# A change to a kernel

A Trainium2 kernel in raw Bass. Each change is traced through the code before it is run; then its result is given, and at the end why.

## The inputs

From the reference program:

~~~python
kernel_name = 'mk_gnn_resnorm_d2_gnn_r8_616a2f'
~~~

The reference program's inputs, by name, type and shape:

~~~text
x: float32 [12500, 16]
src: int32 [400000]
dst: int32 [400000]
edge_attr_3: float32 [400000, 3]
edge_attr_48: float32 [400000, 48]
L0_gnn_fc0_w1: float32 [48, 48]
L0_gnn_fc0_b1: float32 [48]
L0_gnn_fc0_w2: float32 [48, 320]
L0_gnn_fc0_b2: float32 [320]
L0_gnn_fc1_w1: float32 [48, 48]
L0_gnn_fc1_b1: float32 [48]
L0_gnn_fc1_w2: float32 [48, 320]
L0_gnn_fc1_b2: float32 [320]
L0_gnn_bn0_gs: float32 [16]
L0_gnn_bn0_bs: float32 [16]
L0_gnn_bn0_gv: float32 [4]
L0_gnn_bn1_gs: float32 [16]
L0_gnn_bn1_bs: float32 [16]
L1_gnn_W1: float32 [16, 64]
L1_gnn_b1: float32 [64]
L1_gnn_W2: float32 [64, 64]
L1_gnn_b2: float32 [64]
L1_gnn_W3: float32 [64, 16]
L1_gnn_b3: float32 [16]
~~~

## The kernel

This version passes the check below. Parts that the changes do not touch are left out, as marked.

~~~python
from contextlib import ExitStack
import concourse.bass as bass
from concourse import mybir
F32 = mybir.dt.float32
I32 = mybir.dt.int32
ALU = mybir.AluOpType
ACT = mybir.ActivationFunctionType
AX = mybir.AxisListType
N = 12500
E = 400000
P = 128
T = 5
R = 5
GE = P * T
NG = E // GE
ROUNDS = NG // R
W = 32
NP, NA = 125, 100
NS, NV, NC = 16, 4, 3
FE = 48
WN = NS * NS + NS * NV
FT = NS + NV * NC
# ... lines 23 to 28 stand in the diff
EPS = 1e-5
def at_least(eng, sem, value):
    if not isinstance(value, int) or value > 0:
        eng.wait_ge(sem, value)
def exists(g):
    return not isinstance(g, int) or 0 <= g < NG
# ... lines 35 to 42 left out
def group(s, j, off=0):
    return s * R + (j + off), (j + off) % R, s + ((j + off) // R + 1)
# ... lines 45 to 49 left out
    def sb(self, name, shape, dt=F32):
        return self.stack.enter_context(self.nc.sbuf_tensor(f"{self.stage}_{name}", shape, dt))
    def banks(self):
        return [self.stack.enter_context(self.nc.psum_tensor(f"{self.stage}_bank{i}", [P, 512], F32)) for i in range(8)]
    def sem(self, name):
        self.sems.append(self.nc.alloc_semaphore(f"{self.stage}_{name}"))
        return self.sems[-1]
# ... lines 57 to 61 left out
def linker(eng, sem):
    count = [0]
    def link(ins):
        count[0] += 1
        ins.then_inc(sem, 1)
        eng.wait_ge(sem, count[0])
    return link
def prepare(nc, d, k):
    with Scope(nc, "prep") as c:
# ... lines 71 to 80 left out
        low = c.sb("low", [NP, R])
# ... lines 82 to 89 left out
        loads, made, cleared, tables_zero = (c.sem(x) for x in ("loads", "made", "cleared", "tables_zero"))
# ... lines 91 to 94 left out
        w1_cleared = c.sem("w1_cleared")
        GP = NG // NP
        assert GP == R
        with nc.Block() as block:
            @block.sync
# ... lines 100 to 106 stand in the diff
                for acc, f in zip(d["acc"], ACC_F):
                    for table in acc:
                        sp.dma_start(table.rearrange("(p a) f -> p (a f)", p=P), zeros[:, 0:ACC_ROWS // P * f]).then_inc(tables_zero, 16)
                sp.wait_ge(bases, 1)
                sp.dma_start(d["base_f"].rearrange("o (q j) -> (o q) j", q=NP), basef[:, :]).then_inc(bases_out, 16)
                sp.dma_start(d["base_i"].rearrange("o (q j) -> (o q) j", q=NP), basei[:, :]).then_inc(bases_out, 16)
                sp.wait_ge(bases_out, 32)
                sp.dma_start(k["base"][:, :], d["base_f"].partition_broadcast(P).rearrange("q o g -> q (o g)")).then_inc(bases_in, 16)
                sp.dma_start(k["base_i"][:, :], d["base_i"]).then_inc(bases_in, 16)
                sp.wait_ge(units, 1)
                sp.dma_start(d["units"].rearrange("g p c -> (g p c)").rearrange("(q e) -> q e", q=NP), sq[:, :]).then_inc(units_out, 16)
                sp.wait_ge(bases_in, 32)
                sp.wait_ge(consts, 16 * len(k["loads"]))
                sp.wait_ge(tables_zero, 16 * sum(len(a) for a in d["acc"]))
# ... lines 121 to 128 stand in the diff
                nc.gpsimd.iota(pidx[:, :], [[0, 1]], base=0, channel_multiplier=1).then_inc(made, 1)
# ... lines 130 to 140 stand in the diff
                v.wait_ge(loads, 16)
                dst_g = dst_nat[:, :].rearrange("q (j e) -> q j e", j=R)
                link(nc.vector.tensor_copy(first[:, :], dst_g[:, :, 0]))
                link(nc.vector.tensor_scalar(basef[:, :], first[:, :], float(N - W), None, ALU.min))
                link(nc.vector.tensor_copy(basei[:, :], basef[:, :]))
                v.sem_inc(bases, 1)
# ... lines 147 to 152 left out
                nc.vector.tensor_reduce(bad[:, :], over[:, :], AX.X, ALU.add).then_inc(bad_ready, 1)
                v.wait_ge(ev_in, 16)
                link(nc.vector.tensor_tensor(sq[:, :], ev[:, :], ev[:, :], ALU.mult))
                nc.vector.tensor_reduce(norm[:, :], sq[:, :].rearrange("q (e c) -> q e c", c=NC), AX.X, ALU.add).then_inc(squares, 1)
                v.wait_ge(norms, 1)
                link(nc.vector.tensor_scalar(rnorm[:, :], rnorm[:, :], 1e-12, None, ALU.add))
# ... lines 159 to 171 stand in the diff
                link(nc.vector.tensor_scalar(k["flag"][:, :], ps[0][0:1, 0:1], 1.0, None, ALU.min))
            @block.scalar
            def _(act):
                act.wait_ge(squares, 1)
                nc.scalar.activation(rnorm[:, :], norm[:, :], ACT.Sqrt).then_inc(norms, 1)
# ... lines 177 to 183 stand in the diff
    table = d["between"] if second else d["x"]
# ... lines 185 to 197 stand in the diff
        dst_q = c.sb("dst_q", [P, R, 2 * P], I32)
# ... lines 199 to 223 stand in the diff
        x_ready = c.sem("x_ready")
        rows_in = [c.sem(f"rows_in{i}") for i in range(R)]
        w_made = c.sem("w_made")
        w_used = c.sem("w_used")
        sums = c.sem("sums")
        dots = c.sem("dots")
        x_full = c.sem("x_full")
# ... lines 231 to 239 stand in the diff
        tot_ready = c.sem("tot_ready")
        landed = [c.sem(f"landed{t}") for t in range(T)]
        landings = c.sem("landings")
        refills = c.sem("refills")
        asked = c.sem("asked")
        with nc.Block() as block:
            @block.sync
            def _(sp):
                def step(s, j):
                    g, slot, turn = group(s, j)
                    if windowed:
                        base = sp.value_load(k["base_i"][0:1, bass.ds(g, 1)], min_val=0, max_val=N - W)
                    if not windowed:
                        at_least(sp, w_used, (g - R + 1) * T)
                    at_least(sp, h_made, g - R + 1)
                    at_least(sp, same_ready, g - R + 1)
                    at_least(sp, idx_ready, g - R + 1)
                    at_least(sp, msg_ready, g - R + 1)
                    if windowed:
# ... lines 259 to 265 stand in the diff
                        sp.dma_start(dst_q[0:W, slot, P:2 * P], d["dst_rows"][one, 4:5, :].rearrange("o t e -> (o t) e")
                                     .to_broadcast([W, P])).then_inc(loaded[slot], 16)
                        sp.dma_start(win[:, slot, :], table[bass.ds(base, W), :]
                                     .unsqueeze(0).to_broadcast([4, W, row])).then_inc(loaded[slot], 16)
                    else:
                        sp.dma_start(dst_col[:, slot, :], d["dst_cols"][one].rearrange("o p t -> (o p) t")).then_inc(loaded[slot], 16)
                    sp.dma_start(src_row[:, slot, :], d["src_rows"][one].rearrange("o t e -> o (t e)")
# ... lines 273 to 285 stand in the diff
                        return
                    pool.wait_ge(loaded[slot], 16 * nloads * turn)
                    at_least(pool, w_used, (g - R + 1) * T)
                    pool.sem_inc(asked, 1)
# ... lines 290 to 293 left out
                def step(s, j):
                    g, slot, turn = group(s, j)
                    if not windowed:
                        gather(s, j, 1)
                    pool.wait_ge(tot_ready, g + 1)
                    pool.wait_ge(idx_ready, g + 1)
                    for t in range(T):
                        if not isinstance(g, int) or g > 0:
# ... lines 302 to 308 stand in the diff
                for t in range(T):
                    pool.wait_ge(landed[t], 16 * NG)
            @block.tensor
            def _(pe):
                def front(s, j, off):
                    g, slot, turn = group(s, j, off)
                    if not exists(g):
# ... lines 316 to 327 stand in the diff
                                         start=True, stop=True)
                        nc.tensor.matmul(mix_ps[:, 4 * row:5 * row], hot_t[:, slot, P:2 * P], win[:, slot, :],
                                         start=True, stop=True).then_inc(x_made, 1)
# ... lines 331 to 340 stand in the diff
                        return
                    pe.wait_ge(same_ready, g + 1)
                    pe.wait_ge(msg_ready, g + 1)
                    at_least(pe, tot_ready, g)
                    if windowed:
                        ahead = g + 3
                        if isinstance(g, int):
# ... lines 348 to 362 stand in the diff
            def _(act):
                def front(s, j, off):
                    g, slot, turn = group(s, j, off)
                    if not exists(g):
# ... lines 367 to 381 stand in the diff
                    at_least(act, same_ready, g)
                    for t in range(T):
                        ins = nc.scalar.activation(apart[:, t * P:(t + 1) * P], src_row[:, slot, t * P:(t + 1) * P], ACT.Abs,
                                                   bias=src_col[:, slot, t:t + 1], scale=-1.0)
# ... lines 386 to 392 stand in the diff
                    if not exists(g):
# ... lines 394 to 422 stand in the diff
                    else:
                        v.wait_ge(rows_in[slot], 16 * T * turn)
                def dot(s, j, off):
                    g, slot, turn = group(s, j, off)
                    if not second or not exists(g):
                        return
                    if not windowed:
                        v.wait_ge(loaded[slot], 16 * nloads * turn)
                    rows_wait(g, slot, turn)
                    at_least(v, x_full, g)
                    nc.vector.tensor_tensor(vdot[:, :, :, :], xrow[:, slot, :, NS:FT].rearrange("p t (i c) -> p t i c", c=NC),
                                            unit[:, slot, :, :].unsqueeze(2).to_broadcast([P, T, NV, NC]), ALU.mult).then_inc(dots, 1)
                    v.wait_ge(dots, g + 1)
# ... lines 436 to 487 stand in the diff
    with Scope(nc, f"sum{stage}{'w' if windowed else 'g'}") as c:
        src_col = c.sb("src_col", [P, R, T], I32)
        dst_col = c.sb("dst_col", [P, R, T], I32)
        rel = c.sb("rel", [P, R, T])
        rows = c.sb("rows_got", [P, R, T, f])
        hot = c.sb("hot", [P, R if windowed else 1, T, nodes])
        bank = c.banks()
# ... lines 495 to 501 left out
        hot_ready = c.sem("hot_ready")
        made = c.sem("made")
# ... lines 504 to 506 left out
        with nc.Block() as block:
            @block.sync
            def _(sp):
                def step(s, j):
                    g, slot, turn = group(s, j)
                    one = bass.ds(g, 1)
                    at_least(sp, made if windowed else emptied, g - R + 1)
                    sp.sem_inc(refills, 1)
                    if table is not None:
                        sp.dma_start(src_col[:, slot, :], d["src_cols"][one].rearrange("o p t -> (o p) t")).then_inc(src_in[slot], 16)
                over_groups(sp, step)
            @block.scalar
            def _(act):
                def step(s, j):
                    g, slot, turn = group(s, j)
                    at_least(act, hot_ready if windowed else emptied, g - R + 1)
                    act.sem_inc(dst_asked, 1)
                    act.dma_start(dst_col[:, slot, :], d["dst_cols"][bass.ds(g, 1)].rearrange("o p t -> (o p) t")).then_inc(dst_in[slot], 16)
                over_groups(act, step)
            if table is not None:
                @block.gpsimd
                def _(pool):
                    def step(s, j):
                        g, slot, turn = group(s, j)
                        pool.wait_ge(src_in[slot], 16 * turn)
                        at_least(pool, made if windowed else emptied, g - R + 1)
                        pool.sem_inc(asked, 1)
# ... lines 534 to 538 left out
            else:
                @block.gpsimd
                def _(pool):
                    pool.sem_inc(asked, 1)
            def sum_tiles(out, slot, hot_slot):
                for t in range(T):
                    left = k["ones"][:, 0:f] if table is None else rows[:, slot, t, :]
                    mm = nc.tensor.matmul(out, left, hot[:, hot_slot, t, :], start=(t == 0), stop=(t == T - 1))
                return mm
            if windowed:
                @block.tensor
                def _(pe):
                    def step(s, j):
                        g, slot, turn = group(s, j)
                        pe.wait_ge(hot_ready, g + 1)
                        if table is not None:
                            pe.wait_ge(got[slot], 16 * T * turn)
                        at_least(pe, added, g - R + 1)
                        sum_tiles(bank[slot][0:f, 0:W], slot, slot).then_inc(made, 1)
# ... lines 558 to 560 left out
                    def one_hot(s, j, off):
                        g, slot, turn = group(s, j, off)
                        if not exists(g):
                            return
                        v.wait_ge(dst_in[slot], 16 * turn)
                        nc.vector.tensor_scalar(rel[:, slot, :], dst_col[:, slot, :], k["base"][:, bass.ds(g, 1)], None,
                                                ALU.subtract).then_inc(rel_ready, 1)
                        v.wait_ge(rel_ready, g + 1)
                        at_least(v, made, g - R + 1)
                        nc.vector.tensor_tensor(hot[:, slot, :, :], k["iota_w"][:, :].unsqueeze(1).to_broadcast([P, T, W]),
                                                rel[:, slot, :].unsqueeze(2).to_broadcast([P, T, W]), ALU.is_equal).then_inc(hot_ready, 1)
# ... lines 572 to 646 left out
                nc.tensor.matmul(ps[0][0:NP, 0:NS], k["ones"][0:NP, 0:NP], part[:, 0:NS], start=True, stop=True).then_inc(sums_total, 1)
                pe.wait_ge(squares_ready, 1)
                nc.tensor.matmul(ps[1][0:NP, 0:NS + NV], k["ones"][0:NP, 0:NP], part[:, :], start=True, stop=True).then_inc(squares_total, 1)
# ... lines 650 to 709 left out
            mm = nc.tensor.matmul(ps[i % 2][0:f, q * NP:(q + 1) * NP], rows[:, 4 * i + q, :], k["ident"][0:NP, 0:NP], start=True, stop=True)
# ... lines 711 to 726 left out
        deg = c.sb("deg", [NP, NA])
        part = c.sb("part", [NP, NS])
        mean = c.sb("mean", [NP, NS])
        rows = c.sb("rows_out", [NP, NA, NS])
        ps = c.banks()
        tab_in = [c.sem(f"tab_in{t}") for t in range(T)]
        dve, x_in, deg_out, deg_in, sums_ready, sums_total, root_asked, root_ready, rows_ready, rows_stored, made, copied = (
            c.sem(x) for x in ("dve", "x_in", "deg_out", "deg_in", "sums_ready", "sums_total", "root_asked", "root_ready",
                               "rows_ready", "rows_stored", "made", "copied"))
# ... lines 736 to 750 left out
                    nc.tensor.matmul(ps[2 + i][0:NP, 0:NS], k["ones"][0:NP, 0:NP], part[:, :], start=True, stop=True).then_inc(sums_total, 1)
# ... lines 752 to 805 left out
def gcn_nodes(nc, d, k, layer):
    fin = (NS, HID)[layer]
    fout = (HID, NS)[layer]
    wts, bias = k["W"][layer], k["b"][layer]
    TB = 4
    NB = NA // TB
    with Scope(nc, f"gcn{layer}") as c:
# ... lines 813 to 815 left out
        rows = c.sb("rows_out", [NP, NA, NS]) if layer else hid
        ps = c.banks()
        z_made, z_used, turned, turned_out, third_made, third_used, dve, rows_ready, rows_stored, made, copied = (
            c.sem(x) for x in ("z_made", "z_used", "turned", "turned_out", "third_made", "third_used", "dve",
                               "rows_ready", "rows_stored", "made", "copied"))
        hid_ready = c.sem("hid_ready")
        with nc.Block() as block:
# ... lines 823 to 833 left out
                        mm = nc.tensor.matmul(ps[2 + i % 2][0:HID, q * NP:(q + 1) * NP], hid[:, i * TB + q, :], k["ident"][0:NP, 0:NP], start=True, stop=True)
# ... lines 835 to 838 left out
                        mm = nc.tensor.matmul(ps[4 + i % 2][0:NP, q * NS:(q + 1) * NS], hidT[:, i % 2, q * NP:(q + 1) * NP], k["W"][2][:, :], start=True, stop=True)
# ... lines 840 to 843 left out
                        mm = nc.tensor.matmul(ps[i % 2][0:NP, q * HID:(q + 1) * HID], by_node(k["aggT"], fin, i * TB + q), wts[:, :], start=True, stop=True)
# ... lines 845 to 859 left out
            def _(v):
                link = linker(v, dve)
                def table_rows(i):
                    v.wait_ge(third_made, i + 1)
                    tiles = slice(i * TB, (i + 1) * TB)
                    nc.vector.tensor_tensor(rows[:, tiles, :], ps[4 + i % 2][0:NP, 0:TB * NS].rearrange("p (a f) -> p a f", a=TB),
                                            k["dis"][:, tiles].unsqueeze(2).to_broadcast([NP, TB, NS]), ALU.mult).then_inc(rows_ready, 1)
                for i in range(NB):
# ... lines 868 to 871 left out
                    ins = nc.vector.tensor_tensor(tmp[:, b, :, :], ps[b][0:NP, 0:TB * HID].rearrange("p (a f) -> p a f", a=TB), dis, ALU.mult)
                    ins.then_inc(z_used, 1)
                    v.wait_ge(z_used, i + 1)
                    link(nc.vector.tensor_tensor(tmp[:, b, :, :], tmp[:, b, :, :], bias[:, :].unsqueeze(1).to_broadcast([NP, TB, HID]), ALU.add))
                    if layer == 0:
                        nc.vector.scalar_tensor_tensor(hid[:, tiles, :], tmp[:, b, :, :], 0.0, dis, ALU.max, ALU.mult).then_inc(rows_ready, 1)
# ... lines 878 to 884 left out
def last_norm(nc, d, k, out):
    TB = 25
    with Scope(nc, "last") as c:
# ... lines 888 to 892 left out
        made, dve, root_asked, root_ready, y_ready, stored = (c.sem(x) for x in ("made", "dve", "root_asked", "root_ready", "y_ready", "stored"))
        with nc.Block() as block:
            @block.tensor
            def _(pe):
                for i in range(NA // TB):
                    for q in range(TB):
                        mm = nc.tensor.matmul(ps[i][0:NP, q * NS:(q + 1) * NS], by_node(k["aggT"], NS, i * TB + q), k["ident"][0:NS, 0:NS],
                                              start=True, stop=True)
                    mm.then_inc(made, 1)
# ... lines 902 to 906 left out
            def _(v):
                link = linker(v, dve)
                for i in range(NA // TB):
                    v.wait_ge(made, i + 1)
                    tiles = slice(i * TB, (i + 1) * TB)
                    ins = nc.vector.tensor_tensor(y[:, tiles, :], ps[i][0:NP, 0:TB * NS].rearrange("p (a f) -> p a f", a=TB),
# ... lines 913 to 916 left out
                def root():
                    v.sem_inc(root_asked, 1)
                    v.wait_ge(root_ready, 1)
                layer_norm(nc, v, link, sq, y, sq, stat, stat2, root)
                v.sem_inc(y_ready, 1)
# ... lines 922 to 926 left out
def build(nc, a, out):
    with ExitStack() as top:
        def sb(name, shape, dt=F32):
            return top.enter_context(nc.sbuf_tensor(name, shape, dt))
        def dram(name, shape, dt=F32):
            return nc.dram_tensor(name, shape, dt, kind="Internal").ap()
        d = {x: a[x] for x in ("x", "src_cols", "src_rows", "dst_cols", "dst_rows", "ev_cols", "ea_t")}
        d["acc"] = [[dram(f"acc{p}_{t}", (ACC_ROWS, ACC_F[p])) for t in range(T)] for p in range(2)]
        d["units"] = dram("units", (NG, P, T * NC))
        d["base_f"] = dram("base_f", (1, NG))
        d["base_i"] = dram("base_int", (1, NG), I32)
# ... lines 938 to 958 stand in the diff
        def either(program):
            flag = nc.values_load(k["flag"][0:1, 0:1], min_val=0, max_val=1)
            with nc.If(flag < 1):
                program(True)
            with nc.Else():
                program(False)
# ... lines 965 to 971 stand in the diff
                zeroed = c.sem("zeroed")
                with nc.Block() as block:
                    @block.vector
# ... lines 975 to 981 stand in the diff
            either(lambda windowed: sum_pass(nc, d, k, 1, d["gcn"][1], HID, windowed))
            gcn_nodes(nc, d, k, 1)
            either(lambda windowed: sum_pass(nc, d, k, 2, d["gcn"][2], NS, windowed))
            last_norm(nc, d, k, out)
_WEIGHTS = ["L0_gnn_fc0_w1", "L0_gnn_fc0_b1", "L0_gnn_fc1_w1", "L0_gnn_fc1_b1", "L0_gnn_bn0_gs", "L0_gnn_bn0_bs", "L0_gnn_bn0_gv",
            "L0_gnn_bn1_gs", "L0_gnn_bn1_bs", "L1_gnn_W1", "L1_gnn_b1", "L1_gnn_W2", "L1_gnn_b2", "L1_gnn_W3", "L1_gnn_b3"]
def lay_out(inputs):
    import numpy as np
    arrays = {name: np.ascontiguousarray(inputs[name]) for name in ["x", *_WEIGHTS]}
# ... lines 991 to 996 left out
    for i in range(2):
        w = np.concatenate([np.asarray(inputs[f"L0_gnn_fc{i}_w2"]), np.asarray(inputs[f"L0_gnn_fc{i}_b2"])[None]])
        if i == 0:
            scalars = w[:, :NS * NS].reshape(FE + 1, NS, NS).transpose(0, 2, 1)
            vectors = w[:, NS * NS:].reshape(FE + 1, NS, NV).transpose(0, 2, 1)
            w = np.concatenate([vectors, scalars], axis=1)
# ... lines 1003 to 1008 stand in the diff
    from concourse.bass_utils import run_bass_kernel_spmd
    nc = bacc.Bacc("TRN2", target_bir_lowering=False, num_devices=1)
    arrays = lay_out(inputs)
    a = {name: nc.dram_tensor(f"in_{name}", v.shape, mybir.dt.from_np(v.dtype), kind="ExternalInput").ap() for name, v in arrays.items()}
    out = nc.dram_tensor("out_nodes", (N, NS), F32, kind="ExternalOutput").ap()
# ... lines 1014 to 1016 left out
~~~

## The check

Each version is built for the chip and then run in the instruction-level simulator with its race detector on. The run must end, and the outputs must be finite and agree with the reference within bounds. A version can fail by a data race, a semaphore race, a deadlock, NaN or inf, wrong values, a read of memory that it has not written, or a refusal by the build. The simulator fills memory that was never written with NaN and refuses most reads of bytes that still belong to an earlier tile.

## Change 1, to the kernel above

~~~diff
--- before.py
+++ after.py
@@ -23,6 +23,10 @@
 ACC_ROWS = 99 * P
 ACC_F = (32, 16)
 HID = 64
+UP, LOW = 3, 64
+ORDER = (0, 3, 1, 4, 2)
+BITS = 22
+NB = -(-P // BITS)
 CH = 512
 NCH = -(-N // CH)
 AGG_COLS = NCH * CH
@@ -100,7 +104,7 @@
             def _(sp):
                 sp.dma_start(dst_nat[:, :], d["dst_cols"].rearrange("g p t -> (g p t)").rearrange("(q e) -> q e", q=NP)).then_inc(loads, 16)
                 sp.dma_start(ev[:, :], d["ev_cols"].rearrange("g p c -> (g p c)").rearrange("(q e) -> q e", q=NP)).then_inc(ev_in, 16)
-                sp.wait_ge(w1_cleared, 2)
+                sp.wait_ge(w1_cleared, 4)
                 for to, of in k["loads"]:
                     sp.dma_start(to, of).then_inc(consts, 16)
                 sp.wait_ge(cleared, 1)
@@ -121,8 +125,9 @@
                 sp.wait_ge(units_out, 16)
             @block.gpsimd
             def _(pool):
-                for w1 in k["w1"]:
+                for w1, b1 in zip(k["w1"], k["b1"]):
                     nc.gpsimd.memset(w1[:, :], 0.0).then_inc(w1_cleared, 1)
+                    nc.gpsimd.memset(b1[:, :], 1.0).then_inc(w1_cleared, 1)
                 nc.gpsimd.memset(zeros[:, :], 0.0).then_inc(cleared, 1)
                 nc.gpsimd.memset(k["ones"][:, :], 1.0).then_inc(made, 1)
                 nc.gpsimd.memset(k["ident"][:, :], 0.0).then_inc(made, 1)
@@ -130,11 +135,9 @@
                 nc.gpsimd.iota(iota_w[:, :], [[1, W]], base=0, channel_multiplier=0).then_inc(made, 1)
                 nc.gpsimd.iota(iota_c[:, :], [[1, CH]], base=0, channel_multiplier=0).then_inc(made, 1)
                 pool.wait_ge(made, 5)
-                nc.gpsimd.affine_select(out=k["earlier"][:, :], in_=k["ones"][:, :], compare_op=ALU.is_gt, fill=0.0,
-                                        base=0, pattern=[[-1, P]], channel_multiplier=1).then_inc(made, 1)
                 nc.gpsimd.affine_select(out=k["ident"][:, :], in_=k["ident"][:, :], compare_op=ALU.not_equal, fill=1.0,
                                         base=0, pattern=[[-1, P]], channel_multiplier=1).then_inc(made, 1)
-                pool.wait_ge(made, 7)
+                pool.wait_ge(made, 6)
             @block.vector
             def _(v):
                 link = linker(v, dve)
@@ -159,13 +162,14 @@
                 link(nc.vector.reciprocal(norm[:, :], rnorm[:, :]))
                 nc.vector.tensor_tensor(sq[:, :].rearrange("q (e c) -> q e c", c=NC), ev[:, :].rearrange("q (e c) -> q e c", c=NC),
                                         norm[:, :].unsqueeze(2).to_broadcast([NP, E // NP, NC]), ALU.mult).then_inc(units, 1)
-                v.wait_ge(made, 7)
+                v.wait_ge(made, 6)
                 nc.vector.tensor_copy(k["iota_w"][:, :], iota_w[:, :])
                 nc.vector.tensor_copy(k["iota_c"][:, :], iota_c[:, :])
                 link(nc.vector.tensor_scalar(k["spare"][:, :], pidx[:, :], float(N), None, ALU.add))
                 link(nc.vector.tensor_scalar(pmod[:, :], pidx[:, :], W - 1, None, ALU.bitwise_and))
                 link(nc.vector.tensor_copy(pmodf[:, :], pmod[:, :]))
                 nc.vector.tensor_reduce(k["quad"][:, :], k["ident"][:, :].rearrange("p (q i) -> p q i", q=4), AX.X, ALU.add)
+                nc.vector.tensor_reduce(k["fold"][:, :], k["ident"][:, :].rearrange("p (q i) -> p i q", q=4), AX.X, ALU.add)
                 v.wait_ge(bases_in, 32)
                 link(nc.vector.tensor_scalar(k["base_p"][:, :], k["base"][:, :], pmodf[:, 0:1], None, ALU.add))
                 v.wait_ge(bad_sum, 1)
@@ -177,7 +181,7 @@
             @block.tensor
             def _(pe):
                 pe.wait_ge(bad_ready, 1)
-                pe.wait_ge(made, 7)
+                pe.wait_ge(made, 6)
                 nc.tensor.matmul(ps[0][0:NP, 0:1], k["ones"][0:NP, 0:NP], bad[:, :], start=True, stop=True).then_inc(bad_sum, 1)
 def message_pass(nc, d, k, second, windowed):
     nin, nout = (NS + NV, NS) if second else (NS, NV + NS)
@@ -185,13 +189,16 @@
     row = FT if second else NS
     acc = d["acc"][second]
     accw = ACC_F[second]
-    sent = NS if second else FT + 1
     at = 0 if second else NV
-    msgw = NS if second else NV + FT + 1
+    ones_at = nout + NV * NC
+    bits_at = at + accw
+    full = accw if second else accw + NB
+    msgw = at + full
     w1, w2, b1 = k["w1"][second], k["w2"][second], k["b1"][second]
-    nloads = 7 if windowed else 5
+    count_dst = second and windowed
+    nloads = 8 if windowed else 6
     with Scope(nc, f"pass{second}{'w' if windowed else 'g'}") as c:
-        ea = c.sb("ea", [FE, R, GE])
+        ea = c.sb("ea", [P, R, UP * P])
         src_row = c.sb("src_row", [P, R, GE], I32)
         src_col = c.sb("src_col", [P, R, T], I32)
         unit = c.sb("unit", [P, R, T, NC])
@@ -199,25 +206,32 @@
         dst_col = c.sb("dst_col", [P, R, T], I32)
         win = c.sb("win", [P, R, row])
         win_q = c.sb("win_q", [P, R, 4, row])
+        off_node = c.sb("off_node", [P, 2 * P])
         hot_t = c.sb("hot_t", [P, R, 2 * P])
+        counts = c.sb("counts", [P, R])
         xrow = c.sb("xrow", [P, R, T, row])
         vdot = c.sb("vdot", [P, T, NV, NC])
-        hT = c.sb("hT", [FE + 1, R, GE])
+        hT = c.sb("hT", [P, R, UP * P])
         apart = c.sb("apart", [P, GE])
         same = c.sb("same", [P, R, GE])
         prod = c.sb("prod", [P, T, nout, nin])
         msg = c.sb("msg", [P, R, T, msgw])
-        junk = c.sb("junk", [P, GE])
+        places = c.sb("places", [P, T, NB])
         dup = c.sb("dup", [P, T])
-        delta = c.sb("delta", [P, T])
+        delta = c.sb("delta", [P, R, T])
         shift = c.sb("shift", [P, T])
         idx = c.sb("idx", [P, R, T], I32)
-        tot = c.sb("tot", [P, R, T, accw])
+        tot = c.sb("tot", [P, R, T, full])
         bank = c.banks()
-        w_ps, h_ps, mix_ps = bank[0:T], bank[T:T + 2], bank[T + 2]
+        w_ps, h_ps, mix_ps, deg_ps = bank[0:T], bank[T], bank[T + 1], bank[T + 2]
         loaded = [c.sem(f"loaded{i}") for i in range(R)]
         preset = c.sem("preset")
+        cleared = c.sem("cleared")
+        off_ready = c.sem("off_ready")
         hot_ready = c.sem("hot_ready")
+        win_ready = c.sem("win_ready")
+        deg_made = c.sem("deg_made")
+        deg_added = c.sem("deg_added")
         h_made = c.sem("h_made")
         h_ready = c.sem("h_ready")
         x_made = c.sem("x_made")
@@ -231,9 +245,9 @@
         msg_ready = c.sem("msg_ready")
         apart_ready = c.sem("apart_ready")
         same_ready = c.sem("same_ready")
+        places_ready = c.sem("places_ready")
         dups = c.sem("dups")
-        step_a = c.sem("step_a")
-        step_b = c.sem("step_b")
+        shifted = c.sem("shifted")
         idx_ready = c.sem("idx_ready")
         idx_kept = c.sem("idx_kept")
         tot_made = c.sem("tot_made")
@@ -259,7 +273,9 @@
                         at_least(sp, x_made, g - R + 1)
                     sp.sem_inc(refills, 1)
                     one = bass.ds(g, 1)
-                    sp.dma_start(ea[:, slot, :], d["ea_t"][one].rearrange("o f e -> (o f) e")).then_inc(loaded[slot], 16)
+                    sp.dma_start(ea[0:FE, slot, :], d["ea_t"][one].rearrange("o f e -> (o f) e")[:, 0:UP * P]).then_inc(loaded[slot], 16)
+                    sp.dma_start(ea[LOW:LOW + FE, slot, 0:GE - UP * P], d["ea_t"][one].rearrange("o f e -> (o f) e")[:, UP * P:GE]
+                                 ).then_inc(loaded[slot], 16)
                     if windowed:
                         sp.dma_start(dst_q[:, slot, 0:P], d["dst_rows"][one, 0:4, :].rearrange("o t e -> (o t) e")
                                      .unsqueeze(1).to_broadcast([4, W, P])).then_inc(loaded[slot], 16)
@@ -273,13 +289,12 @@
                                  .to_broadcast([P, GE])).then_inc(loaded[slot], 16)
                     sp.dma_start(src_col[:, slot, :], d["src_cols"][one].rearrange("o p t -> (o p) t")).then_inc(loaded[slot], 16)
                     sp.dma_start(unit[:, slot, :, :], d["units"][one].rearrange("o p c -> (o p) c")).then_inc(loaded[slot], 16)
+                sp.wait_ge(cleared, 2)
                 over_groups(sp, step)
             @block.gpsimd
             def _(pool):
-                nc.gpsimd.memset(hT[:, :, :], 1.0).then_inc(preset, 1)
-                nc.gpsimd.memset(msg[:, :, :, :], 1.0).then_inc(preset, 1)
-                nc.gpsimd.memset(tot[:, :, :, :], 0.0).then_inc(preset, 1)
-                nc.gpsimd.memset(hot_t[:, :, :], 0.0).then_inc(preset, 1)
+                nc.gpsimd.memset(ea[:, :, :], 0.0).then_inc(cleared, 1)
+                nc.gpsimd.memset(dst_q[:, :, :], -W - P).then_inc(cleared, 1)
                 def gather(s, j, off):
                     g, slot, turn = group(s, j, off)
                     if not exists(g):
@@ -302,7 +317,7 @@
                             pool.wait_ge(landed[t], 16 * g)
                             pool.sem_inc(landings, 1)
                         pool.indirect_dma_start(acc[t], bass.IndirectOffsetOnAxis(ap=idx[:, slot, t:t + 1], axis=0),
-                                                tot[:, slot, t, :], None, compute_op=ALU.add).then_inc(landed[t], 16)
+                                                tot[:, slot, t, 0:accw], None, compute_op=ALU.add).then_inc(landed[t], 16)
                 if not windowed:
                     gather(0, 0, 0)
                 over_groups(pool, step)
@@ -316,12 +331,10 @@
                         return
                     pe.wait_ge(loaded[slot], 16 * nloads * turn)
                     at_least(pe, h_ready, g)
-                    for half in range(2):
-                        mm = nc.tensor.matmul(h_ps[half][:, 0:GE // 2], w1[:, :], ea[:, slot, half * GE // 2:(half + 1) * GE // 2],
-                                              start=True, stop=True)
-                    mm.then_inc(h_made, 1)
+                    nc.tensor.matmul(h_ps[:, 0:UP * P], w1[:, :], ea[:, slot, :], start=True, stop=True).then_inc(h_made, 1)
                     if windowed:
                         pe.wait_ge(hot_ready, g + 1)
+                        pe.wait_ge(win_ready, g + 1)
                         at_least(pe, x_ready, g)
                         at_least(pe, tot_ready, g - 2)
                         nc.tensor.matmul(mix_ps[:, 0:4 * row], hot_t[:, slot, 0:P], win_q[:, slot, :, :].rearrange("p q f -> p (q f)"),
@@ -331,10 +344,17 @@
                 def weights(s, j):
                     g, slot, turn = group(s, j)
                     pe.wait_ge(h_ready, g + 1)
-                    for t in range(T):
-                        at_least(pe, w_used, (g - 1) * T + t + 1)
-                        nc.tensor.matmul(w_ps[t][:, 0:nin * nout], hT[:, slot, t * P:(t + 1) * P], w2[:, :],
+                    for i, t in enumerate(ORDER):
+                        at_least(pe, w_used, (g - 1) * T + i + 1)
+                        low, col = (0, t) if t < UP else (LOW, t - UP)
+                        nc.tensor.matmul(w_ps[t][:, 0:nin * nout], hT[low:low + FE + 1, slot, col * P:(col + 1) * P], w2[low:low + FE + 1, :],
                                          start=True, stop=True).then_inc(w_made, 1)
+                def count(s, j):
+                    g, slot, turn = group(s, j)
+                    pe.wait_ge(hot_ready, g + 1)
+                    at_least(pe, deg_added, g)
+                    nc.tensor.matmul(deg_ps[0:1, 0:W], counts[:, slot:slot + 1], k["fold"][:, :],
+                                     start=True, stop=True).then_inc(deg_made, 1)
                 def sum_same(s, j, off):
                     g, slot, turn = group(s, j, off)
                     if not exists(g):
@@ -348,15 +368,19 @@
                             ahead = min(ahead, NG)
                         pe.wait_ge(x_ready, ahead)
                     for t in range(T):
-                        mm = nc.tensor.matmul(mix_ps[:, 256 + t * accw:256 + t * accw + sent], same[:, slot, t * P:(t + 1) * P],
-                                              msg[:, slot, t, at:at + sent], start=True, stop=True)
+                        mm = nc.tensor.matmul(mix_ps[:, 256 + t * full:256 + (t + 1) * full], same[:, slot, t * P:(t + 1) * P],
+                                              msg[:, slot, t, at:at + full], start=True, stop=True)
                     mm.then_inc(tot_made, 1)
-                pe.wait_ge(preset, 4)
+                pe.wait_ge(cleared, 2)
+                if not second:
+                    pe.wait_ge(preset, 3)
                 front(0, 0, 0)
                 def step(s, j):
                     front(s, j, 1)
                     weights(s, j)
                     sum_same(s, j, -1)
+                    if count_dst:
+                        count(s, j)
                 over_groups(pe, step)
                 sum_same(ROUNDS - 1, R - 1, 0)
             @block.scalar
@@ -367,15 +391,26 @@
                         return
                     act.wait_ge(h_made, g + 1)
                     at_least(act, w_made, (g - R + 1) * T)
-                    for half in range(2):
-                        ins = nc.scalar.activation(hT[0:FE, slot, half * GE // 2:(half + 1) * GE // 2], h_ps[half][0:FE, 0:GE // 2],
-                                                   ACT.Relu, bias=b1[:, 0:1])
-                    ins.then_inc(h_ready, 1)
+                    nc.scalar.activation(hT[:, slot, :], h_ps[:, 0:UP * P], ACT.Relu, bias=b1[:, 0:1]).then_inc(h_ready, 1)
                     if windowed:
                         act.wait_ge(x_made, g + 1)
                         at_least(act, w_used, (g - R + 1) * T)
                         nc.scalar.activation(xrow[:, slot, :, :].rearrange("p t f -> p (t f)"), mix_ps[:, 0:T * row],
                                              ACT.Copy).then_inc(x_ready, 1)
+                def one_hot(s, j, off):
+                    g, slot, turn = group(s, j, off)
+                    if not windowed or not exists(g):
+                        return
+                    act.wait_ge(loaded[slot], 16 * nloads * turn)
+                    at_least(act, hot_ready, g)
+                    at_least(act, x_made, g - R + 1)
+                    if count_dst:
+                        at_least(act, deg_made, g - R + 1)
+                    nc.scalar.activation(off_node[:, :], dst_q[:, slot, :], ACT.Abs, bias=k["base_p"][:, bass.ds(g, 1)],
+                                         scale=-1.0).then_inc(off_ready, 1)
+                    act.wait_ge(off_ready, g + 1)
+                    nc.scalar.activation(hot_t[:, slot, :], off_node[:, :], ACT.Relu, bias=1.0, scale=-1.0,
+                                         accum_out=counts[:, slot:slot + 1] if count_dst else None).then_inc(hot_ready, 1)
                 def equal(s, j):
                     g, slot, turn = group(s, j)
                     act.wait_ge(loaded[slot], 16 * nloads * turn)
@@ -386,7 +421,9 @@
                     ins.then_inc(apart_ready, 1)
                     act.wait_ge(apart_ready, g + 1)
                     at_least(act, tot_made, g - R + 1)
-                    at_least(act, idx_ready, g - R + 1)
+                    if not second:
+                        at_least(act, idx_ready, g - R + 1)
+                        nc.scalar.activation(delta[:, slot, :], src_col[:, slot, :], ACT.Identity, bias=k["spare"][:, 0:1], scale=-1.0)
                     nc.scalar.activation(same[:, slot, :], apart[:, :], ACT.Relu, bias=1.0, scale=-1.0).then_inc(same_ready, 1)
                 def sums_out(s, j, off):
                     g, slot, turn = group(s, j, off)
@@ -394,29 +431,59 @@
                         return
                     act.wait_ge(tot_made, g + 1)
                     at_least(act, landings, (g - R + 1) * T)
-                    nc.scalar.activation(tot[:, slot, :, 0:sent], mix_ps[:, 256:256 + T * accw].rearrange("p (t f) -> p t f", t=T)[:, :, 0:sent],
+                    if not second:
+                        at_least(act, idx_ready, g - R + 1)
+                    nc.scalar.activation(tot[:, slot, :, :].rearrange("p t f -> p (t f)"), mix_ps[:, 256:256 + T * full],
                                          ACT.Copy).then_inc(tot_ready, 1)
-                act.wait_ge(preset, 4)
+                one_hot(0, 0, 0)
+                one_hot(0, 1, 0)
                 front(0, 0, 0)
                 def step(s, j):
                     front(s, j, 1)
+                    one_hot(s, j, 2)
                     equal(s, j)
                     sums_out(s, j, -1)
                 over_groups(act, step)
                 sums_out(ROUNDS - 1, R - 1, 0)
             @block.vector
             def _(v):
-                def one_hot(s, j, off):
+                def window(s, j, off):
                     g, slot, turn = group(s, j, off)
                     if not windowed or not exists(g):
                         return
                     v.wait_ge(loaded[slot], 16 * nloads * turn)
                     at_least(v, x_made, g - R + 1)
-                    nc.vector.tensor_scalar(hot_t[:, slot, 0:P], dst_q[:, slot, 0:P], k["base_p"][:, bass.ds(g, 1)], None, ALU.is_equal)
-                    nc.vector.tensor_scalar(hot_t[0:W, slot, P:2 * P], dst_q[0:W, slot, P:2 * P], k["base_p"][0:W, bass.ds(g, 1)],
-                                            None, ALU.is_equal)
                     nc.vector.tensor_tensor(win_q[:, slot, :, :], win[:, slot, :].unsqueeze(1).to_broadcast([P, 4, row]),
-                                            k["quad"][:, :].unsqueeze(2).to_broadcast([P, 4, row]), ALU.mult).then_inc(hot_ready, 1)
+                                            k["quad"][:, :].unsqueeze(2).to_broadcast([P, 4, row]), ALU.mult).then_inc(win_ready, 1)
+                def degrees(s, j, off):
+                    g, slot, turn = group(s, j, off)
+                    if not count_dst or not exists(g):
+                        return
+                    base = v.value_load(k["base_i"][0:1, bass.ds(g, 1)], min_val=0, max_val=N - W)
+                    v.wait_ge(deg_made, g + 1)
+                    at_least(v, deg_added, g)
+                    nodes = k["aggT"][0:1, bass.ds(base, W)]
+                    nc.vector.tensor_tensor(nodes, nodes, deg_ps[0:1, 0:W], ALU.add).then_inc(deg_added, 1)
+                def rows_to_add(s, j, off):
+                    g, slot, turn = group(s, j, off)
+                    if not exists(g):
+                        return
+                    at_least(v, landings, (g - R + 1) * T)
+                    if second:
+                        nc.vector.tensor_copy(idx[:, slot, :], k["rows"][:, bass.ds(g * T, T)]).then_inc(idx_ready, 1)
+                        return
+                    v.wait_ge(tot_ready, g + 1)
+                    nc.vector.tensor_tensor(places[:, :, :], tot[:, slot, :, accw:full], k["before"][:, :].unsqueeze(1).to_broadcast([P, T, NB]),
+                                            ALU.mult).then_inc(places_ready, 1)
+                    v.wait_ge(places_ready, g + 1)
+                    nc.vector.tensor_reduce(dup[:, :], places[:, :, :], AX.X, ALU.add).then_inc(dups, 1)
+                    v.wait_ge(dups, g + 1)
+                    nc.vector.scalar_tensor_tensor(shift[:, :], dup[:, :], k["limit"][:, 0:1], delta[:, slot, :],
+                                                   ALU.is_ge, ALU.mult).then_inc(shifted, 1)
+                    v.wait_ge(shifted, g + 1)
+                    nc.vector.tensor_tensor(idx[:, slot, :], shift[:, :], src_col[:, slot, :], ALU.add).then_inc(idx_ready, 1)
+                    v.wait_ge(idx_ready, g + 1)
+                    nc.vector.tensor_copy(k["rows"][:, bass.ds(g * T, T)], idx[:, slot, :]).then_inc(idx_kept, 1)
                 def rows_wait(g, slot, turn):
                     if windowed:
                         v.wait_ge(x_ready, g + 1)
@@ -436,52 +503,42 @@
                     nc.vector.tensor_reduce(xrow[:, slot, :, NS:NS + NV], vdot[:, :, :, :], AX.X, ALU.add).then_inc(x_full, 1)
                 def step(s, j):
                     g, slot, turn = group(s, j)
+                    degrees(s, j, -1)
                     if second:
                         v.wait_ge(x_full, g + 1)
                     else:
                         rows_wait(g, slot, turn)
-                    at_least(v, sums, g)
-                    for t in range(T):
-                        v.wait_ge(w_made, g * T + t + 1)
+                    at_least(v, msg_ready if second else sums, g)
+                    for i, t in enumerate(ORDER):
+                        v.wait_ge(w_made, g * T + i + 1)
                         nc.vector.tensor_tensor(prod[:, t, :, :], w_ps[t][:, 0:nin * nout].rearrange("p (o i) -> p o i", i=nin),
                                                 xrow[:, slot, t, 0:nin].unsqueeze(1).to_broadcast([P, nout, nin]),
                                                 ALU.mult).then_inc(w_used, 1)
-                    one_hot(s, j, 2)
+                    window(s, j, 2)
                     dot(s, j, 1)
+                    rows_to_add(s, j, 0 if second else -1)
                     v.wait_ge(loaded[slot], 16 * nloads * turn)
-                    at_least(v, landings, (g - R + 1) * T)
-                    if second:
-                        nc.vector.tensor_copy(idx[:, slot, :], k["rows"][:, bass.ds(g * T, T)]).then_inc(idx_ready, 1)
-                    else:
-                        v.wait_ge(same_ready, g + 1)
-                        nc.vector.tensor_scalar(delta[:, :], src_col[:, slot, :], -1.0, k["spare"][:, 0:1], ALU.mult, ALU.add)
-                        for t in range(T):
-                            ins = nc.vector.tensor_tensor_reduce(junk[:, t * P:(t + 1) * P], same[:, slot, t * P:(t + 1) * P], k["earlier"][:, :],
-                                                                 1.0, 0.0, ALU.mult, ALU.add, dup[:, t:t + 1])
-                        ins.then_inc(dups, 1)
                     v.wait_ge(w_used, (g + 1) * T)
                     at_least(v, tot_made, g - R + 1)
-                    nc.vector.tensor_reduce(msg[:, slot, :, 0:nout], prod[:, :, :, :].rearrange("p t o i -> p (t o) i")
-                                            .rearrange("p (t o) i -> p t o i", t=T), AX.X, ALU.add).then_inc(sums, 1)
+                    nc.vector.tensor_reduce(msg[:, slot, :, 0:nout], prod[:, :, :, :], AX.X, ALU.add).then_inc(msg_ready if second else sums, 1)
                     if not second:
-                        v.wait_ge(dups, g + 1)
-                        nc.vector.scalar_tensor_tensor(shift[:, :], dup[:, :], 0.0, delta[:, :], ALU.is_gt, ALU.mult).then_inc(step_a, 1)
-                    v.wait_ge(sums, g + 1)
-                    if second:
-                        v.sem_inc(msg_ready, 1)
-                    else:
+                        v.wait_ge(sums, g + 1)
                         nc.vector.tensor_tensor(msg[:, slot, :, nout:nout + NV * NC].rearrange("p t (i c) -> p t i c", c=NC),
                                                 msg[:, slot, :, 0:NV].unsqueeze(3).to_broadcast([P, T, NV, NC]),
                                                 unit[:, slot, :, :].unsqueeze(2).to_broadcast([P, T, NV, NC]), ALU.mult).then_inc(msg_ready, 1)
-                        v.wait_ge(step_a, g + 1)
-                        nc.vector.tensor_tensor(idx[:, slot, :], shift[:, :], src_col[:, slot, :], ALU.add).then_inc(idx_ready, 1)
-                        v.wait_ge(idx_ready, g + 1)
-                        nc.vector.tensor_copy(k["rows"][:, bass.ds(g * T, T)], idx[:, slot, :]).then_inc(idx_kept, 1)
-                v.wait_ge(preset, 4)
-                one_hot(0, 0, 0)
-                one_hot(0, 1, 0)
+                if not second:
+                    nc.vector.memset(msg[:, :, :, ones_at:ones_at + 1], 1.0).then_inc(preset, 1)
+                    nc.vector.memset(msg[:, :, :, ones_at + 1:bits_at], 0.0).then_inc(preset, 1)
+                    for slot in range(R):
+                        ins = nc.vector.tensor_copy(msg[:, slot, :, bits_at:msgw], k["powers"][:, :].unsqueeze(1).to_broadcast([P, T, NB]))
+                    ins.then_inc(preset, 1)
+                window(0, 0, 0)
+                window(0, 1, 0)
                 dot(0, 0, 0)
                 over_groups(v, step)
+                degrees(ROUNDS - 1, R - 1, 0)
+                if not second:
+                    rows_to_add(ROUNDS - 1, R - 1, 0)
 def sum_pass(nc, d, k, stage, table, f, windowed):
     agg = k["aggT"]
     nodes = W if windowed else CH
@@ -938,21 +995,23 @@
         d["between"] = dram("between", (N, FT))
         d["degree"] = dram("degree", (1, N))
         d["gcn"] = [dram(f"gcn{i}", (N, f)) for i, f in enumerate((NS, HID, NS))]
-        k = {"ones": sb("ones", [P, P]), "ident": sb("ident", [P, P]), "earlier": sb("earlier", [P, P]),
+        k = {"ones": sb("ones", [P, P]), "ident": sb("ident", [P, P]), "fold": sb("fold", [P, W]),
+             "powers": sb("powers", [P, NB]), "before": sb("before", [P, NB]), "limit": sb("limit", [P, 1]),
              "iota_w": sb("iota_wf", [P, W]), "iota_c": sb("iota_cf", [P, CH]), "quad": sb("quad", [P, 4]),
              "spare": sb("spare", [P, 1]), "base": sb("base", [P, NG]), "base_p": sb("base_p", [P, NG]),
              "base_i": sb("base_i", [1, NG], I32), "flag": sb("flag", [1, 1], I32), "rows": sb("rows", [P, NG * T], I32),
              "rcount": sb("rcount", [NP, NA]), "x1": sb("x1", [NP, NA, NS]), "dis": sb("dis", [NP, NA]),
-             "w1": [sb(f"fc{i}_w1", [FE, P]) for i in range(2)], "w2": [sb(f"fc{i}_w2", [FE + 1, WN]) for i in range(2)],
-             "b1": [sb(f"fc{i}_b1", [FE, 1]) for i in range(2)],
+             "w1": [sb(f"fc{i}_w1", [P, P]) for i in range(2)], "w2": [sb(f"fc{i}_w2", [P, WN]) for i in range(2)],
+             "b1": [sb(f"fc{i}_b1", [P, 1]) for i in range(2)],
              "W": [sb("W1", [NS, HID]), sb("W2", [HID, HID]), sb("W3", [HID, NS])],
              "b": [sb("b1", [NP, HID]), sb("b2", [NP, HID]), sb("b3", [NP, NS])],
              "bn0_gs": sb("bn0_gs", [NP, NS]), "bn0_bs": sb("bn0_bs", [NP, NS]), "bn0_gv": sb("bn0_gv", [NP, NV]),
              "bn1_gs": sb("bn1_gs", [NP, NS]), "bn1_bs": sb("bn1_bs", [NP, NS])}
         row = lambda ap, n: ap.rearrange("(o f) -> o f", o=1).to_broadcast([NP, n])
-        k["loads"] = [(k["w1"][i][:, 0:FE], a[f"L0_gnn_fc{i}_w1"]) for i in range(2)]
-        k["loads"] += [(k["w2"][i][:, :], a[f"w2_{i}"]) for i in range(2)]
-        k["loads"] += [(k["b1"][i][:, :], a[f"L0_gnn_fc{i}_b1"].rearrange("(f o) -> f o", o=1)) for i in range(2)]
+        k["loads"] = [(k["w1"][i][at:at + FE, at:at + FE], a[f"L0_gnn_fc{i}_w1"]) for i in range(2) for at in (0, LOW)]
+        k["loads"] += [(k["w2"][i][at:at + FE + 1, :], a[f"w2_{i}"]) for i in range(2) for at in (0, LOW)]
+        k["loads"] += [(k["b1"][i][at:at + FE, :], a[f"L0_gnn_fc{i}_b1"].rearrange("(f o) -> f o", o=1)) for i in range(2) for at in (0, LOW)]
+        k["loads"] += [(k[x][:, :], a[x]) for x in ("powers", "before", "limit")]
         k["loads"] += [(k["W"][i][:, :], a[f"L1_gnn_W{i + 1}"]) for i in range(3)]
         k["loads"] += [(k["b"][i][:, :], row(a[f"L1_gnn_b{i + 1}"], (HID, HID, NS)[i])) for i in range(3)]
         k["loads"] += [(k[x][:, :], row(a[f"L0_gnn_{x}"], NV if x == "bn0_gv" else NS)) for x in ("bn0_gs", "bn0_bs", "bn0_gv", "bn1_gs", "bn1_bs")]
@@ -965,7 +1024,6 @@
         prepare(nc, d, k)
         either(lambda windowed: message_pass(nc, d, k, 0, windowed))
         mean_nodes(nc, d, k)
-        either(lambda windowed: message_pass(nc, d, k, 1, windowed))
         with nc.sbuf_tensor("aggT", [HID, AGG_COLS], F32) as agg:
             k["aggT"] = agg
             with Scope(nc, "zero") as c:
@@ -975,7 +1033,11 @@
                     def _(v):
                         nc.vector.memset(agg[:, :], 0.0).then_inc(zeroed, 1)
                         v.wait_ge(zeroed, 1)
-            either(lambda windowed: sum_pass(nc, d, k, "deg", None, 1, windowed))
+            def second_pass(windowed):
+                message_pass(nc, d, k, 1, windowed)
+                if not windowed:
+                    sum_pass(nc, d, k, "deg", None, 1, False)
+            either(second_pass)
             first_norm(nc, d, k)
             either(lambda windowed: sum_pass(nc, d, k, 0, d["gcn"][0], NS, windowed))
             gcn_nodes(nc, d, k, 0)
@@ -1003,6 +1065,10 @@
         else:
             w = w.reshape(FE + 1, NS + NV, NS).transpose(0, 2, 1)
         arrays[f"w2_{i}"] = np.ascontiguousarray(w.reshape(FE + 1, WN))
+    e, b = np.arange(P)[:, None], np.arange(NB)[None, :]
+    arrays["powers"] = np.where(e // BITS == b, 2.0 ** (BITS - 1 - e % BITS), 0.0).astype(np.float32)
+    arrays["before"] = np.where(e // BITS == b, 1.0, np.where(e // BITS > b, 2.0 ** BITS, 0.0)).astype(np.float32)
+    arrays["limit"] = (2.0 ** (BITS - e % BITS)).astype(np.float32)
     return arrays
 def kernel(**inputs):
     import concourse.bacc as bacc
~~~

### Trace

1. The hunks in order.
- Constants `UP, LOW, ORDER, BITS, NB`, with NB = ceil(128/22) = 6.
- `prepare`: `b1` memset to 1.0, `w1_cleared` target 4, `earlier` removed, `made` target 6, new `k["fold"]`.
- `message_pass` sizes: `full`, `msgw`, `nloads` 8/6, `count_dst`.
- Tiles: `ea` and `hT` [128, 5, 384], `off_node`, `counts`, `places`, `delta` per slot, `tot` width `full`. Banks: `h_ps` 5, `mix_ps` 6, `deg_ps` 7.
- Semaphores `cleared`, `off_ready`, `win_ready`, `deg_made`, `deg_added`, `places_ready`, `shifted`.
- sync: two `ea` loads. gpsimd: memsets of `ea` and `dst_q`; the scatter sends `0:accw`.
- tensor: one `h_ps` matmul, weights in `ORDER`, `count`, wider `sum_same`.
- scalar: `one_hot`, `delta`, whole-tile `hT` and `tot`.
- vector: `window`, `degrees`, `rows_to_add`, presets.
- `build`: new `k` tiles and loads, second pass inside the `aggT` scope, windowed degree pass dropped. `lay_out`: three tables.

2. First layer. `w1` is zeroed, then loaded at [0:48,0:48] and [64:112,64:112]. Column c of `ea` holds edge c in rows 0..47 and edge 384+c in rows 64..111 for c<256; the rest is zero from the memset. Do rows 48 and 112 of `hT` become 1? `b1` is memset to 1.0 and loaded only on 0:48 and 64:112, so these rows are Relu(0+1)=1. The loads wait for `w1_cleared` 4, and the loop makes 2×2 increments. Both bias rows are right.

3. Second layer. t=0..2 use hT[0:49], columns t·128; t=3,4 use hT[64:113], columns 0 and 128. `w2` is loaded at both places, 49 rows each, so operands start on equal partitions, 0 or 64. Different row tiles of one tiling mode must not write one bank and quadrant together: tiles 0 and 64 write different `w_ps[t]`. PE waits `(g-1)*T+i+1` and DVE consumes in the same `ORDER`, so t=3 is i=1 on both sides. The Trainium skill (TensorE, packing small matmuls) has MATMULs ending in program order, so the counts identify the matmul.

4. Bank widths. `h_ps` takes 384 columns. `mix_ps` in pass 0 ends at 256+5·38=446, in pass 1 at 256+80=336. The x part ends at 80 or 140. All fit in 512.

5. Loads. Windowed: ea, ea, dst_q, dst_q, win, src_row, src_col, unit = 8. Otherwise: ea, ea, dst_col, src_row, src_col, unit = 6. Both equal `nloads`. Sync waits `cleared` 2 before the first refill, so no load precedes its memset.

6. One-hot. `dst_q` columns 128..255 on partitions 32..127 stay at -160, so |base_p+160| gives Relu of a negative number, 0. Elsewhere integers give exactly 1 on equality. `off_node` is single: the write for g waits `hot_ready` g, after group g-1's read. `hot_t` waits `x_made` g-4, `counts` waits `deg_made` g-4. Can sync refill `dst_q` under the ACT read? Sync waits `x_made` g-R+1, and PE raised that only after `hot_ready`; `win` is covered likewise through `win_ready`.

7. Degrees. `counts[p]` is the number of edges in tile p//32 at base+p%32, plus tile 4 for p<32. `fold[p,i]` sums ident over q, 1 where p%32=i. The product is the window's degree. `accum_out` is written before `hot_ready`, which `count` awaits. PE rewrites `deg_ps` after `deg_added` g; DVE's overlapping in-place updates also wait `deg_added` g. The add has one PSUM input and one SBUF input. The last group is handled by `degrees(ROUNDS - 1, R - 1, 0)`. The zero Block for `aggT` precedes the pass, and the other branch keeps `sum_pass`. `first_norm` is left out; row 0 of `aggT` is where `sum_pass` with f=1 has its row too, as far as printed.

8. Message columns, pass 0: at=4, scalars 4..19, vectors 20..31, ones 32, zeros 33..35, bits 36..41. `tot` 0..31 is therefore 28 values, one count and three zeros, replacing the old memset. PE waits `preset` 3, matching three increments. In pass 1 all 16 columns are written by the reduce, whose increment now goes to `msg_ready`; the next products wait it.

9. Duplicate test. For p=0, limit 2^22; own block sum has at most bits 21..0, below 2^22, so no shift. For p=1, limit 2^21; own bit 2^20 plus later bits stay below, an equal edge 0 gives 2^21 and passes `is_ge`. For p=22, limit 2^22; an equal edge in block 0 gives at least 1·2^22. Without earlier blocks the sums stay below 2^22 and exact in fp32; with them rounding cannot drop below the limit. The result equals the old test.

10. `rows_to_add` in pass 0 runs for g-1 within step g. It waits `tot_ready`, which ACT raises after `equal(g-1)` wrote `delta`. ACT rewrites `delta` and `tot` only after `idx_ready` g-4; the scatter's read is covered by `landings`. Sync reloads `src_col` after the same `idx_ready` count. `places`, `dup`, `shift` are chained by `places_ready`, `dups`, `shifted`, `idx_ready`. The final call serves group 624.

11. Can the later `rows_to_add` close a cycle? Take DVE step 10: it needs `tot_ready` 10, from ACT step 10 (`front(11)`, `one_hot(12)`, `equal(10)`, `sums_out(9)`). `front(11)` needs PE `front(11)`, which needs `win_ready` 12 (DVE step 9) and `hot_ready` 12 (ACT step 9). `one_hot(12)` needs load 12, which needs `idx_ready` 8, made by DVE step 8. `sums_out(9)` needs PE `sum_same(9)`: `msg_ready` 10 from DVE step 9, and `x_ready` 12 from ACT `front(11)`. PE `weights(10)` needs `w_used` 50, DVE step 9. PE `count(9)`, passed before in pass 1, needs `deg_added` 9, at the start of DVE step 9. No edge returns. At the start, windows 0 and 1 are made by DVE and hots 0 and 1 by ACT before `front(0)`. At the end `ahead` is capped at NG.

12. `mix_ps` conflicts: `front(g)` waits `tot_ready` g-2, and the latest earlier `sum_same` is g-3; `sum_same(g)` waits x_ready g+3, all x parts written by then. No two engines meet in bank 6.

13. Space in pass 1: the `k` tiles are about 36 KB, `aggT` 51,200 B, the pass about 71 KB, total near 158 KB against about 208 KiB usable. Far from the limit.

14. Prepare: `made` is ones, ident, three iotas = 5, then `affine_select` = 6, matching all three waits. `fold` reads ident after that. Whether `earlier` is used in left-out lines cannot be seen; its printed uses are all gone. `NB` in `gcn_nodes` is local.

15. Weighing: no fault was met. The riskiest new access is the DVE update of overlapping `aggT` windows fed by the accumulated `counts`; `at_least(v, deg_added, g)` closes it. Residual risk lies in the register-indexed bias on ACT and in `accum_out`. The forecast is a pass.

Verdict before the run: it passes the check (chance of passing: 86 in 100).

### Result

The version passed the check.

## Why change 1 passed

A near version deadlocked:

~~~text
DeadlockException: Deadlock detected!
simulate(): machine quiescent with 44 timeline(s) still parked — deadlock:
  core 0 I-5418: parked on SemWait { wait: SyncWait { sync_type: semaphore, id: 128, ant_name: Some("pass1w_same_ready"), wait_mode: sem_ge_reg, wait_value: None, wait_reg: Some("SP_tmp_5412") }, receive_overhead_ns: 0 }
  core 0 I-5812: parked on SemWait { wait: SyncWait { sync_type: semaphore, id: 135, ant_name: Some("pass1w_tot_ready"), wait_mode: sem_ge_imm, wait_value: Some(1), wait_reg: None }, receive_overhead_ns: 8 }
[cut]
~~~

From that version to this one (the hunks that bear on the fault; 4 others are left out):

~~~diff
--- before.py
+++ after.py
@@ -335,8 +336,4 @@
                         pe.wait_ge(hot_ready, g + 1)
                         pe.wait_ge(win_ready, g + 1)
-                        if count_dst:
-                            at_least(pe, deg_added, g)
-                            nc.tensor.matmul(deg_ps[0:1, 0:W], counts[:, slot:slot + 1], k["fold"][:, :],
-                                             start=True, stop=True).then_inc(deg_made, 1)
                         at_least(pe, x_ready, g)
                         at_least(pe, tot_ready, g - 2)
@@ -348,9 +345,15 @@
                     g, slot, turn = group(s, j)
                     pe.wait_ge(h_ready, g + 1)
-                    for t in range(T):
-                        at_least(pe, w_used, (g - 1) * T + t + 1)
+                    for i, t in enumerate(ORDER):
+                        at_least(pe, w_used, (g - 1) * T + i + 1)
                         low, col = (0, t) if t < UP else (LOW, t - UP)
                         nc.tensor.matmul(w_ps[t][:, 0:nin * nout], hT[low:low + FE + 1, slot, col * P:(col + 1) * P], w2[low:low + FE + 1, :],
                                          start=True, stop=True).then_inc(w_made, 1)
+                def count(s, j):
+                    g, slot, turn = group(s, j)
+                    pe.wait_ge(hot_ready, g + 1)
+                    at_least(pe, deg_added, g)
+                    nc.tensor.matmul(deg_ps[0:1, 0:W], counts[:, slot:slot + 1], k["fold"][:, :],
+                                     start=True, stop=True).then_inc(deg_made, 1)
                 def sum_same(s, j, off):
                     g, slot, turn = group(s, j, off)
@@ -377,4 +380,6 @@
                     weights(s, j)
                     sum_same(s, j, -1)
+                    if count_dst:
+                        count(s, j)
                 over_groups(pe, step)
                 sum_same(ROUNDS - 1, R - 1, 0)
@@ -495,4 +504,5 @@
                 def step(s, j):
                     g, slot, turn = group(s, j)
+                    degrees(s, j, -1)
                     if second:
                         v.wait_ge(x_full, g + 1)
@@ -500,12 +510,10 @@
                         rows_wait(g, slot, turn)
                     at_least(v, msg_ready if second else sums, g)
-                    for t in range(T):
-                        v.wait_ge(w_made, g * T + t + 1)
+                    for i, t in enumerate(ORDER):
+                        v.wait_ge(w_made, g * T + i + 1)
                         nc.vector.tensor_tensor(prod[:, t, :, :], w_ps[t][:, 0:nin * nout].rearrange("p (o i) -> p o i", i=nin),
                                                 xrow[:, slot, t, 0:nin].unsqueeze(1).to_broadcast([P, nout, nin]),
                                                 ALU.mult).then_inc(w_used, 1)
                     window(s, j, 2)
-                    if count_dst:
-                        degrees(s, j)
                     dot(s, j, 1)
                     rows_to_add(s, j, 0 if second else -1)
~~~

The order most easily broken is the degree exchange between tensor and vector queues. In the passing kernel, tensor `step` runs `front(s, j, 1)`, `weights(s, j)`, `sum_same(s, j, -1)`, then `count(s, j)`. Count g waits for `deg_added` g, which `degrees(s, j, -1)` supplies at the head of vector step g. That call waits for `deg_made` g, raised by count g-1 in the previous tensor step. Neither wait points forward.

In the near version the count matmul sat inside `front`. In tensor step 0, `front` for group 1 ran `at_least(pe, deg_added, g)`, needing 1. That increment came from `degrees(s, j)` in vector step 0, after the products. The first product waits for `w_made` 1, made by `weights(0)`, which stands behind `front(1)` on the tensor queue. The two queues wait on each other in the first step.

The message names `pass1w_tot_ready` waiting for 1, as expected if no sums were formed, and `pass1w_same_ready`. Both look like followers; the cut list does not print the pair, so the message alone does not show it, though the code's cycle is certain. The deciding rule comes from the code: a wait must not need an increment queued behind it. The simulator pass says nothing about the chip.

The trace in hindsight. The forecast was right. Step 11 decided it: it followed both queues and found "PE count(9)" needing `deg_added` 9 from the start of vector step 9. Its treatment is incomplete: it never follows the vector wait `v.wait_ge(deg_made, g + 1)`, which for group 9, at the head of vector step 10, needs 10 from count 9 in tensor step 9, behind `weights(9)` and `sum_same(8)`. Those need nothing later than vector step 8, and count 9 itself only the head of vector step 9, so no cycle forms. Step 7 relied on left-out lines for how `first_norm` reads the degree row, and step 14 left open whether `earlier` is used elsewhere. The result settles both, along with the doubts about the indexed bias and `accum_out`, for the simulator only.

To carry over. When a two-way handshake is added between engines that already exchange work, check at group 0 and 1 that each new wait is met by an increment queued ahead of everything that depends on the waiting engine's later instructions.
